# A change to a kernel

A Trainium2 kernel in raw Bass. Each change is traced through the code before it is run; then its result is given, and at the end why.

## The inputs

The reference program's inputs, by name, type and shape:

~~~text
x: float32 [128, 768]
src: int32 [2176]
dst: int32 [2176]
edge_attr_256: float32 [2176, 256]
L0_gnn_Wn: float32 [768, 768]
L0_gnn_bn: float32 [768]
L0_gnn_We: float32 [768, 256]
L0_gnn_be: float32 [768]
L0_gnn_W1: float32 [3, 768, 1536]
L0_gnn_b1: float32 [3, 768]
L0_gnn_ln_g: float32 [3, 768]
L0_gnn_ln_b: float32 [3, 768]
L0_gnn_W2: float32 [3, 768, 768]
L0_gnn_b2: float32 [3, 768]
L0_gnn_Wqkv: float32 [2304, 768]
L0_gnn_bqkv: float32 [2304]
L0_gnn_Wo: float32 [768, 768]
L0_gnn_bo: float32 [768]
L1_gnn_W: float32 [64, 64]
L1_gnn_attn_l: float32 [1, 12, 64]
L1_gnn_attn_r: float32 [1, 12, 64]
L1_gnn_W_res: float32 [64, 64]
L2_gnn_W1: float32 [768, 768]
L2_gnn_att_src1: float32 [768]
L2_gnn_att_dst1: float32 [768]
L2_gnn_b1: float32 [768]
L2_gnn_W2: float32 [768, 768]
L2_gnn_att_src2: float32 [768]
L2_gnn_att_dst2: float32 [768]
L2_gnn_b2: float32 [768]
L3_gnn_W1: float32 [768, 1024]
L3_gnn_a_src1: float32 [4, 256]
L3_gnn_a_dst1: float32 [4, 256]
L3_gnn_b1: float32 [1024]
L3_gnn_g1: float32 [1024]
L3_gnn_be1: float32 [1024]
L3_gnn_Wr1: float32 [768, 1024]
L3_gnn_br1: float32 [1024]
L3_gnn_W2: float32 [1024, 768]
L3_gnn_a_src2: float32 [1, 768]
L3_gnn_a_dst2: float32 [1, 768]
L3_gnn_b2: float32 [768]
L3_gnn_g2: float32 [768]
L3_gnn_be2: float32 [768]
L3_gnn_Wr2: float32 [1024, 768]
L3_gnn_br2: float32 [768]
~~~

## The kernel

This version passes the check below. Parts that the changes do not touch are left out, as marked.

~~~python
import concourse.bass as bass
from concourse import mybir
from contextlib import ExitStack
F32 = mybir.dt.float32
BF16 = mybir.dt.bfloat16
F32R = mybir.dt.float32r
I32 = mybir.dt.int32
ALU = mybir.AluOpType
ACT = mybir.ActivationFunctionType
AX = mybir.AxisListType
P = 128
D = 768
DE = 256
E = 2176
EC = E // P
KC = D // P
HALF = D // 2
HC = 3
LAYERS = 3
H0, DH = 8, 96
H1, O1 = 12, 64
H3, O3 = 4, 256
D3 = H3 * O3
K3 = D3 // P
SLOPE = 0.2
EPS = 1e-5
MASKED = -1e30
UNIT = 1536
REGION = 9
RING = 2 * REGION
# ... lines 31 to 37 stand in the diff
    return (0 if u < U_Q else u // REGION % 2) * REGION * UNIT + u % REGION * UNIT
LATE = [*range(U_V, U_V + 3), *range(U_WO, U_WO + 3), *range(U_G1, U_R1), *range(U_G2, U_END)]
def high_place(u):
    if U_V <= u < U_V + 3:
        return (u - U_V) * UNIT
    if U_WO <= u < U_WO + 3:
# ... lines 44 to 51 left out
ROWS = [
    [("bn", D)] + [("b1", LAYERS * D), ("b2", LAYERS * D)] + [("bo", D), ("c2b", D)],
    [("bqkv", 3 * D), ("g1b", D3), ("g2b", D), ("r2b", D), ("ln2b", D)],
]
ROW_BASE = [0, 32]
ROW_LEN = [sum(n for _, n in g) for g in ROWS]
ROW_COLS = [n // P for n in ROW_LEN]
# ... lines 59 to 65 left out
COL_LNB = COL_LNG + LAYERS * KC
COL_R1B = COL_LNB + LAYERS * KC
COLS = COL_R1B + K3
ATT_AT = {"c1": (0, 2 * D), "c2": (2 * D, 2 * D), "g1": (4 * D, 2 * D3), "g2": (4 * D + 2 * D3, 2 * D)}
CONV = {"c1": 0, "c2": 1, "g1": 2, "g2": 3}
W_START, W_WEIGHTS, W_HOTS, W_NORM, W_PROB, W_BLOCK, W_COPY, W_B1 = 8, 12, 8, 10, 4, 12, 2, 6
# ... lines 72 to 74 left out
def gnn_kernel(nc, x_in, src_in, dst_in, edge_in, stream_in, cols_in, rows_in, blk_in, blka_in, att_in, out):
    ctx = ExitStack()
    with ctx:
# ... lines 78 to 80 left out
        def sem(name):
            if name not in sems:
                sems[name] = ctx.enter_context(nc.semaphore(name))
            return sems[name]
        def sb_under(name, shape, parts):
            with nc.sbuf_tensor(name, shape, F32) as whole:
                pass
            return whole, [sb(*p) for p in parts]
# ... lines 89 to 94 left out
        row3 = sb("row3", [P, max(ROW_LEN)], BF16)
        ones3 = sb("ones3", [P, P], BF16)
        parts = sb("parts", [P, 3, sum(ROW_COLS)], BF16)
        cols = sb("cols", [P, COLS])
        lncol = sb("lncol", [P, 2 * KC])
        warm = sb("warm", [P, 512], BF16)
        ident = sb("ident", [P, P])
        identb = sb("identb", [P, P], BF16)
        onesf = sb("onesf", [P, P])
# ... lines 104 to 106 left out
        cnt = sb("cnt", [P, P])
        cnt_self = sb("cnt_self", [P, P])
        cntT = sb("cntT", [P, P])
        mixT = sb("mixT", [P, P])
        mask1 = sb("mask1", [P, 4, P], BF16)
        mask2 = sb("mask2", [P, 4, P], BF16)
        deg = sb("deg", [P, 1])
        degB = sb("degB", [P, P])
        x = sb("x", [P, D])
        nodes = sb("nodes", [P, D])
        actT = sb("actT", [P, KC, P])
        hidT = sb("hidT", [P, K3, P])
        norm = sb("norm", [P, D3])
        edge_sum = norm[:, 0:DE]
        edge_sumT = norm[:, DE:2 * DE].rearrange("p (k n) -> p k n", k=2)
# ... lines 122 to 133 left out
        blk = sb("blk", [P, 2 * O1])
        blka = sb("blka", [O1, 2 * O1 + 2 * H1])
        wlr = sb("wlr", [P, 2 * H1])
        RG = 2 * H1 * P + 4 * D + 4 * H0 * P - D
        with nc.sbuf_tensor("edge_parts", [P, EC * (2 * P + DE)], F32R) as edge_parts:
# ... lines 139 to 145 left out
        def part(at, n):
            return region[:, at:at + n]
        dst_hot = edge_parts[:, 0:EC * P].rearrange("p (k n) -> p k n", k=EC)
        src_edge = edge_parts[:, EC * P:EC * (2 * P + DE)].rearrange("p (k n) -> p k n", k=EC)
        E0 = (REGION - 3) * UNIT
        features = ring[:, E0:E0 + EC * DE].rearrange("p (k n) -> p k n", k=EC)
        features_low = lows_r[:, E0:E0 + EC * DE].rearrange("p (k n) -> p k n", k=EC)
        assert EC * DE <= 3 * UNIT
        TAIL = EC * (2 * P + DE)
        rows_f, rows_r = part(TAIL, sum(ROW_COLS)), part(TAIL + sum(ROW_COLS), sum(ROW_COLS))
        colf, maskf = part(TAIL + 2 * sum(ROW_COLS), P), part(TAIL + 2 * sum(ROW_COLS) + P, 2 * P)
        assert TAIL + 2 * sum(ROW_COLS) + 3 * P <= RG
        junk = [nodes[:, 0:HALF], nodes[:, HALF:D]]
        w_l = part(0, H1 * P).rearrange("p (h n) -> p h n", h=H1)
        w_r = part(H1 * P, H1 * P).rearrange("p (h n) -> p h n", h=H1)
        A0 = 2 * H1 * P
# ... lines 162 to 164 left out
        e12 = part(A0, H1 * P).rearrange("p (h n) -> p h n", h=H1)
        alphaT12 = part(A0 + H1 * P, H1 * P).rearrange("p (h n) -> p h n", h=H1)
# ... lines 167 to 176 left out
        bank = [ctx.enter_context(nc.psum_tensor(f"bank{i}", [P, 512], F32)) for i in range(8)]
        A, T, G = bank[0:4], bank[4:6], bank[6:8]
        NB = [G[0], G[1], A[0], A[1]]
        scratch = nc.dram_tensor("row_parts", [3, sum(ROW_LEN)], BF16).ap()
        block = ctx.enter_context(nc.Block())
        @block.sync
        def _(sp):
            def load(row, at, j):
                sp.dma_start(ring[:, at:at + UNIT],
                             stream_in[bass.ds(row, 1), :, :].rearrange("o p n -> (o p) n")
                             ).then_inc(sem(f"weights{j}_in"), 16)
            def load_edges(i):
                k = slice(EDGE_CUTS[i], EDGE_CUTS[i + 1])
                sp.dma_start(features[:, k, :], edge_in[:, k, :]).then_inc(sem(f"edges{i}_in"), 16)
# ... lines 191 to 227 stand in the diff
                           2 * l + 1 + (j // 3 if j < 6 else int(j > 6)))
                sp.nop(nofuse=True)
                sp.wait_ge(sem(f"weights{j}_in"), 16 * l + (32 if j < PRELUDE else 16))
                sp.nop(nofuse=True)
            with sp.Fori(0, LAYERS - 1) as l:
                for j in range(REGION):
                    layer_read(l, j)
                    load(l * REGION + (PRELUDE + REGION + j), j * UNIT, j)
            def follow(u):
                j = u % REGION
                sp.wait_ge(sem(f"weights{j}_in"), 16 * (u // REGION - (0 if j < PRELUDE else 1)))
                load(unit_index(u), place(u), j)
            for u in range(U_Q, U_V):
                layer_read(LAYERS - 1, u % REGION)
                load(unit_index(u), place(u), u % REGION)
            load_vectors("c2")
            for u in range(U_C1, U_C2):
                sp.wait_ge(sem(f"weights{u % REGION}_in"), 16 * (U_Q // REGION + (1 if u % REGION < PRELUDE else 0)))
                load(unit_index(u), place(u), u % REGION)
            for u in range(U_V, U_V + 3):
                layer_read(LAYERS - 1, u % REGION)
                load(unit_index(u), place(u), u % REGION)
            for u in range(U_C2, U_C2 + 3):
                follow(u)
            sp.wait_ge(sem("q_proj"), 2)
            for u in range(U_WO, U_WO + 3):
                follow(u)
            sp.wait_ge(sem("v_proj"), 2)
            for u in (*range(U_G1, U_G1 + 3), *range(U_G1 + 6, U_G1 + REGION)):
                follow(u)
            sp.wait_ge(sem("out_proj"), 2)
            for u in range(U_G1 + 3, U_G1 + 6):
                follow(u)
            sp.wait_ge(sem("b1_agg"), 2)
            load_vectors("g1")
            load_vectors("g2")
            sp.dma_start(gain2, att_in[:, GAIN2_AT:GAIN2_AT + D].partition_broadcast(P)).then_inc(sem("gain2_in"), 16)
            sp.wait_ge(sem("c1_proj"), 2)
            sp.wait_ge(sem("c1_watt"), 1)
            for u in range(U_R2 + 1, U_R2 + 3):
                follow(u)
            sp.wait_ge(sem("c2_proj"), 1)
            sp.wait_ge(sem("c2_watt"), 1)
            follow(U_R2 + 3)
            sp.wait_ge(sem("g1_proj"), 2)
            for u in range(U_G1 + REGION, U_R2 + 1):
                follow(u)
            for i in range(2):
                sp.wait_ge(sem("out_ready"), i + 1)
                sp.dma_start(out[:, i * HALF:(i + 1) * HALF], norm[:, i * HALF:(i + 1) * HALF]
                             ).then_inc(sem("out_stored"), 16)
            sp.wait_ge(sem("out_stored"), 32)
        @block.gpsimd
        def _(pool):
# ... lines 282 to 284 left out
            pool.memset(onesf[:, :], 1.0).then_inc(sem("constants"), 1)
# ... lines 286 to 300 left out
            pool.wait_ge(sem("edge_sums"), 1)
# ... lines 302 to 304 left out
            pool.wait_ge(sem("wlr"), 1)
# ... lines 306 to 315 left out
        def _(pe):
            def keep_warm(bank_, n):
                for _ in range(n):
                    pe.matmul(bank_[:, :], warm[:, 0:P], warm[:, :], start=True, stop=True)
            def arrived(u, j):
                pe.wait_ge(sem(f"weights{j}_in"), 16 * (u // REGION + (1 if j < PRELUDE else 0)))
            def add_row(dst, name, at, n, start=False, stop=True):
                g, off = ROW_AT[name]
                b = ROW_BASE[g]
                return pe.matmul(dst[:, 0:n], ones3[b:b + 3, :], row3[b:b + 3, bass.ds(at + off, n)],
                                 start=start, stop=stop)
            def products(u0, bank_, lhsT, chunks, half, w, ks, ready=None, stop=False):
                for k in ks:
                    b = (half * chunks + k) * w
                    u = u0 + b // UNIT
                    if b % UNIT == 0 or k == ks[0]:
                        arrived(u, u % REGION)
                    if ready is not None:
                        ready(k)
                    o = place(u) + b % UNIT
                    mm = pe.matmul(bank_[:, 0:w], lhsT[:, k, :], ring[:, o:o + w],
                                   start=(k == 0), stop=(stop and k == chunks - 1))
                return mm
            def project(u0, banks, lhsT, chunks, done, row=None, at=0, more=None, w=HALF, ready=None):
                for half in range(2):
                    mm = products(u0, banks[half], lhsT, chunks, half, w, range(chunks),
                                  ready if half == 0 else None, stop=row is None)
                    if row is not None:
                        mm = add_row(banks[half], row, at + half * w, w)
# ... lines 345 to 349 left out
            def late_products(u0, bank_, parts_, chunks, half, w, passes=("high", "low"), ready=None, ks=None,
                              stop=False):
                high, low = parts_
                ks = range(chunks) if ks is None else ks
                for which in passes:
                    for k in ks:
                        b = (half * chunks + k) * w
                        u = u0 + b // UNIT
                        wh, wl = high_place(u) + b % UNIT, place(u) + b % UNIT
                        if ready is not None:
                            ready(which, k)
                        if which == "high":
                            if (b % UNIT == 0 or k == ks[0]) and u in LATE:
                                pe.wait_ge(sem("late_low"), LATE.index(u) + 1)
                            elif b % UNIT == 0 or k == ks[0]:
                                layer_unit(LAYERS, u % REGION)
                            pe.matmul(bank_[:, 0:w], high[:, k, :], rounded(wh, w), start=(k == 0), stop=False)
                            mm = pe.matmul(bank_[:, 0:w], high[:, k, :], rounded(wl, w), start=False, stop=False)
                        else:
                            mm = pe.matmul(bank_[:, 0:w], low[:, k, :], rounded(wh, w), start=False,
                                           stop=(stop and k == chunks - 1))
                return mm
            def late_project(u0, banks, parts_, done, row, at, ready=None, more=None):
                for half in range(2):
                    late_products(u0, banks[half], parts_, KC, half, HALF, ready=ready if half == 0 else None)
                    add_row(banks[half], row, at + half * HALF, HALF).then_inc(sem(done), 1)
                    if more is not None:
                        more(half)
            def halves_of_actT(n):
                def ready(k):
                    if k % HC == 0:
                        pe.wait_ge(sem("actT"), n + k // HC)
                return ready
            def transposes(src, banks, done, per=HC, n=KC):
                for c in range(n):
                    mm = pe.transpose(banks[c // per][:, (c % per) * P:(c % per + 1) * P],
# ... lines 386 to 428 stand in the diff
                    o = place(U_WE) + k * D + c * P
                    mm = pe.matmul(A[2 + c // HC][:, (c % HC) * P:(c % HC + 1) * P], ring[:, o:o + P],
# ... lines 431 to 442 stand in the diff
                    ready()
                    if b % UNIT == 0 or k == 0:
                        layer_unit(l, b // UNIT)
                    pe.matmul(bank_[:, 0:HALF], high, highs_r[:, b:b + HALF],
                              start=(k == 0), stop=False)
                    pe.matmul(bank_[:, 0:HALF], high, lows_r[:, b:b + HALF],
                              start=False, stop=False)
                for k, (_, low, _, ready) in enumerate(xs):
                    b = b0 + k * HALF
                    ready()
                    pe.matmul(bank_[:, 0:HALF], low, highs_r[:, b:b + HALF],
                              start=False, stop=False)
                add_row(bank_, *bias).then_inc(sem(done), 1)
            def after(*waits):
                def ready():
                    for name, value in waits:
# ... lines 459 to 475 stand in the diff
                xs += [(agg_high[:, k, :], agg_low[:, k, :],
                        after(*([("agg_high", 2 * l + (1 + k // HC))] if k % HC == 0 else [])),
                        after(*([("agg_low", 2 * l + (1 + k // HC))] if k % HC == 0 else []))) for k in range(KC)]
                for half in range(2):
                    split_products(l, A[half], half * 2 * KC * HALF, xs, ("b1", l * D + half * HALF, HALF),
                                   "hidden_proj")
                keep_warm(A[2], W_NORM)
                for c in range(KC):
                    if c < 2:
                        pe.wait_ge(sem("hidden_norm_a"), 2 * l + (c + 1))
                    if c == HC:
                        pe.wait_ge(sem("hidden_norm_b"), l + 1)
                    pe.transpose(T[c // HC][:, (c % HC) * P:(c % HC + 1) * P], norm[:, c * P:(c + 1) * P],
                                 ident[:, :]).then_inc(sem("hidT_psum"), 1)
                xs = [(hid_high[:, k, :], hid_low[:, k, :],
                       after(("hid_high_a", HC * l + (k + 1)) if k < HC else ("hid_high_b", l + 1)),
                       after(("hid_low", 2 * l + (1 + k // HC)))) for k in range(KC)]
# ... lines 493 to 499 stand in the diff
                for c in range(HC):
                    cc = half * HC + c
                    mm = pe.transpose(T[half][:, c * P:(c + 1) * P], nodes[:, cc * P:(cc + 1) * P], ident[:, :])
                mm.then_inc(sem("actT_psum"), 1)
            late_project(U_Q, A[0:2], (act_high, act_low), "q_proj", "bqkv", 0,
                         lambda which, k: pe.wait_ge(sem("act_" + which), 2 * LAYERS + k // HC + 1)
                         if k % HC == 0 else None)
            project(U_K, A[2:4], actT, KC, "k_proj", "bqkv", D, ready=halves_of_actT(3))
            def head_transposes(src, banks, done):
                for h in range(H0):
                    mm = pe.transpose(banks[h // 4][0:DH, (h % 4) * P:(h % 4 + 1) * P],
                                      src[:, h * DH:(h + 1) * DH], ident[:, :])
# ... lines 512 to 519 left out
            late_project(U_V, G, (act_high, act_low), "v_proj", "bqkv", 2 * D, more=between)
# ... lines 521 to 528 left out
            for b in range(2):
                keep_warm(G[0], W_PROB)
                pe.wait_ge(sem("prob"), b + 1)
                for h in range(4 * b, 4 * b + 4):
                    mm = pe.transpose(T[b][:, (h % 4) * P:(h % 4 + 1) * P], prob[:, h, :], ident[:, :])
# ... lines 534 to 540 left out
            for half in range(2):
                pe.wait_ge(sem("attended"), half + 1)
                for c in range(HC):
                    cc = half * HC + c
                    mm = pe.transpose(G[half][:, c * P:(c + 1) * P], norm[:, cc * P:(cc + 1) * P], ident[:, :])
# ... lines 546 to 548 left out
            def x_transposes(n):
                keep_warm(G[0], W_BLOCK)
                for half in range(2):
                    pe.wait_ge(sem("x_ready"), 2 * n + half + 1)
                    for c in range(HC):
                        cc = half * HC + c
                        mm = pe.transpose(T[half][:, c * P:(c + 1) * P], x[:, cc * P:(cc + 1) * P], ident[:, :])
                    mm.then_inc(sem("actT_psum"), 1)
                keep_warm(G[0], W_COPY)
            x_transposes(0)
            pe.wait_ge(sem("actT"), 6)
# ... lines 560 to 563 left out
            for b in range(3):
                pe.matmul(EB[b][:, :], identb[:, :], mask1[:, :, :].rearrange("p h n -> p (h n)"),
                          start=True, stop=True)
                for h in range(4 * b, 4 * b + 4):
                    o = EB[b][:, (h % 4) * P:(h % 4 + 1) * P]
                    pe.matmul(o, w_l[:, h, :], actT[:, h // 2, :], start=False, stop=True, skip_group_check=True)
                    mm = pe.matmul(o, actT[:, h // 2, :], w_r[:, h, :], start=False, stop=True,
                                   skip_group_check=True)
# ... lines 572 to 620 left out
            def convolve(u0, banks, lhsT, name):
                products(u0, banks[0], lhsT, KC, 0, HALF, range(KC), stop=True).then_inc(sem(name + "_proj"), 1)
# ... lines 623 to 625 left out
                products(u0, banks[1], lhsT, KC, 1, HALF, [KC - 1], stop=True).then_inc(sem(name + "_proj"), 1)
                pe.wait_ge(sem("conv_alphaT"), CONV[name] + 1)
            x_transposes(1)
            pe.wait_ge(sem("actT"), 8)
# ... lines 630 to 640 left out
            for half in range(2):
# ... lines 642 to 644 left out
                add_row(A[half], "c2b", half * HALF, HALF).then_inc(sem("c2_agg"), 1)
            x_transposes(2)
            for half in range(2):
                late_products(U_G1, A[half], (act_high, act_low), KC, half, 512, stop=True, ready=None if half else (
                    lambda which, k: pe.wait_ge(sem("act_" + which), 2 * LAYERS + 3 + k // HC)
                    if k % HC == 0 else None)).then_inc(sem("g1_proj"), 1)
            pe.wait_ge(sem("actT"), 10)
# ... lines 652 to 668 left out
            for half in range(2):
                add_row(T[half], "g1b", half * 512, 512, start=True)
                pe.wait_ge(sem("conv_h"), 2 * CONV["g1"] + half + 1)
                for h in (2 * half, 2 * half + 1):
                    mm = pe.matmul(T[half][:, (h % 2) * O3:(h % 2 + 1) * O3], alphaT4[:, h, :],
                                   h_nat[:, h * O3:(h + 1) * O3], start=False, stop=True, skip_group_check=True)
                mm.then_inc(sem("g1_agg"), 1)
            keep_warm(A[0], W_NORM)
            for c in range(K3):
                if c % 4 == 0:
                    pe.wait_ge(sem("g1_norm"), c // 4 + 1)
                mm = pe.transpose(NB[c // 2][:, (c % 2) * P:(c % 2 + 1) * P], norm[:, c * P:(c + 1) * P],
                                  ident[:, :])
# ... lines 682 to 687 left out
            for half in range(2):
                late_products(U_G2, T[half], deep, K3, half, HALF, ["low"], stop=True, ready=None if half else (
# ... lines 690 to 693 left out
            def residual_rows(half):
                add_row(A[2 + half], "r2b", half * HALF, HALF, stop=False)
                add_row(A[2 + half], "ln2b", half * HALF, HALF).then_inc(sem("r2_proj"), 1)
            second_residual(0, ["high"])
            logits(G[0], 1, "g2")
            second_residual(0, ["low"])
            residual_rows(0)
            second_residual(1, ["high"], range(4))
            alpha_transposes(G[1], 1, "g2")
            second_residual(1, ["low"], range(4))
            pe.wait_ge(sem("conv_alphaT"), CONV["g2"] + 1)
            for i in range(2):
# ... lines 706 to 708 left out
                add_row(A[i], "g2b", i * HALF, HALF).then_inc(sem("g2_agg"), 1)
            second_residual(1, ["high", "low"], range(4, K3))
            residual_rows(1)
        @block.scalar
        def _(act):
            def copy_actT(n):
                for half in range(2):
                    act.wait_ge(sem("actT_psum"), n + half + 1)
                    act.copy(actT[:, half * HC:(half + 1) * HC, :].rearrange("p k n -> p (k n)"),
                             T[half][:, 0:HALF]).then_inc(sem("actT"), 1)
            def high_part(l, j):
                act.wait_ge(sem(f"weights{j}_in"), 16 * l + (32 if j < PRELUDE else 16))
# ... lines 721 to 742 stand in the diff
                    s = slice(half * HC, (half + 1) * HC)
                    act.wait_ge(sem("actT_psum"), 2 * l + (3 + half))
                    act.copy(act_high[:, s, :].rearrange("p k n -> p (k n)"), T[half][:, 0:HALF]
                             ).then_inc(sem("act_high"), 1)
                for half in range(2):
                    s = slice(half * HC, (half + 1) * HC)
                    act.wait_ge(sem("agg_full"), 2 * l + (half + 1))
                    act.copy(agg_high[:, s, :].rearrange("p k n -> p (k n)"),
                             agg_full[:, s, :].rearrange("p k n -> p (k n)")).then_inc(sem("agg_high"), 1)
                for j in range(3, REGION):
                    high_part(l, j)
                act.wait_ge(sem("hidden_proj"), 2 * l + 1)
                act.nop(nofuse=True)
                high_part(l + 1, 0)
                act.wait_ge(sem("ln_shift"), l + 1)
                act.activation(norm[:, HALF:D], A[1][:, 0:HALF], ACT.Identity, bias=mrs[:, 0:1],
                               scale=rstd[:, 0:1]).then_inc(sem("hidden_norm_b"), 1)
                act.wait_ge(sem("lncol"), 2 * l + 2)
                act.wait_ge(sem("hidT_psum"), KC * l + HC)
                for dst, done in ((hid_high, "hid_high_a"), (hidT, "hid_full")):
                    for c in range(HC):
                        act.activation(dst[:, c, :], T[0][:, c * P:(c + 1) * P], ACT.Relu,
                                       bias=lncol[:, KC + c:KC + c + 1], scale=lncol[:, c:c + 1]
                                       ).then_inc(sem(done), 1)
                for j in (1, 2):
                    high_part(l + 1, j)
            with act.Fori(0, LAYERS) as l:
                layer(l)
            def high_copies(n, banks, dst, src_ready, done):
                for half in range(2):
                    act.wait_ge(sem(src_ready), n + half + 1)
                    act.copy(dst[:, half * HC:(half + 1) * HC, :].rearrange("p k n -> p (k n)"),
                             banks[half][:, 0:HALF]).then_inc(sem(done), 1)
            def late_high(u):
                act.wait_ge(sem(f"weights{u % REGION}_in"), 16 * (u // REGION + (1 if u % REGION < PRELUDE else 0)))
                act.copy(rounded(high_place(u), UNIT), ring[:, place(u):place(u) + UNIT]
                         ).then_inc(sem("late_high"), 1)
            high_copies(2 * LAYERS + 2, T, act_high, "actT_psum", "act_high")
            copy_actT(2 * LAYERS + 2)
# ... lines 782 to 784 left out
            for half in range(2):
                act.wait_ge(sem("k_proj"), half + 1)
                act.copy(k_nat[:, half * HALF:(half + 1) * HALF], A[2 + half][:, 0:HALF]).then_inc(sem("k_nat"), 1)
            for u in range(U_WO, U_WO + 3):
                late_high(u)
            for b in range(2):
                act.wait_ge(sem("qT_psum"), b + 1)
                act.copy(qT[0:DH, 4 * b:4 * b + 4, :].rearrange("p h n -> p (h n)"), T[b][0:DH, :]
# ... lines 793 to 797 left out
            for half in range(2):
                act.wait_ge(sem("v_proj"), half + 1)
                act.copy(v_nat[:, half * HALF:(half + 1) * HALF], G[half][:, 0:HALF]).then_inc(sem("v_nat"), 1)
# ... lines 801 to 805 left out
            act.copy(probT[:, 0:4, :].rearrange("p h n -> p (h n)"), T[0][:, :]).then_inc(sem("probT"), 1)
            act.wait_ge(sem("probT_psum"), 2)
            act.copy(probT[:, 4:8, :].rearrange("p h n -> p (h n)"), T[1][:, :]).then_inc(sem("probT"), 1)
# ... lines 809 to 815 left out
            for b in range(3):
# ... lines 817 to 820 left out
                if b < 2:
                    act.wait_ge(sem("ft_psum"), b + 1)
                    act.copy(h_nat[:, b * HALF:(b + 1) * HALF], A[b][:, 0:HALF]).then_inc(sem("ft"), 1)
# ... lines 824 to 831 left out
            def copy_h(banks, w, half, name):
                act.wait_ge(sem(name + "_proj"), half + 1)
                act.copy(h_nat[:, half * w:(half + 1) * w], banks[half][:, 0:w]).then_inc(sem("conv_h"), 1)
# ... lines 835 to 852 left out
            copy_actT(2 * LAYERS + 6)
# ... lines 854 to 858 left out
            for c in range(HC):
                act.wait_ge(sem("c1_agg"), HC)
                act.activation(hidT[:, c, :], T[0][:, c * P:(c + 1) * P], ACT.Relu,
                               bias=cols[:, COL_C1B + c:COL_C1B + c + 1]).then_inc(sem("c1_outT_a"), 1)
# ... lines 863 to 868 left out
            high_copies(2 * LAYERS + 8, T, act_high, "actT_psum", "act_high")
            copy_actT(2 * LAYERS + 8)
# ... lines 871 to 881 left out
            for c in range(K3):
                if c % 2 == 0:
                    act.wait_ge(sem("g1_normT_psum"), c // 2 + 1)
                act.activation(hidT[:, c, :], NB[c // 2][:, (c % 2) * P:(c % 2 + 1) * P], ACT.Relu,
                               bias=cols[:, COL_G1B + c:COL_G1B + c + 1],
                               scale=cols[:, COL_G1G + c:COL_G1G + c + 1]).then_inc(sem("g1_relu"), 1)
# ... lines 888 to 895 left out
        def _(v):
            done = [0]
            def step(ins):
                done[0] = done[0] + 1
                ins.then_inc(sem("vector_step"), 1)
                v.wait_ge(sem("vector_step"), done[0])
# ... lines 902 to 907 stand in the diff
            cb = colf[:, :].unsqueeze(1).broadcast_to([P, EC, P])
            v.tensor_tensor(dst_hot, edge_f[:, EC:2 * EC].unsqueeze(2).broadcast_to([P, EC, P]), cb,
# ... lines 910 to 926 stand in the diff
                v.wait_ge(sem("weight_high"), REGION * l + (j + 1))
# ... lines 928 to 946 stand in the diff
            for i, m in enumerate((mask1, mask2)):
                v.tensor_copy(m[:, :, :], maskf[:, i * P:(i + 1) * P].unsqueeze(1).broadcast_to([P, 4, P])
                              ).then_inc(sem("masks"), 1)
            v.wait_ge(sem("blk_in"), 16)
            v.wait_ge(sem("bd_zero"), 1)
            for i in range(2):
# ... lines 953 to 960 stand in the diff
            for c in range(KC):
                if c % HC == 0:
                    v.wait_ge(sem("edge_proj"), c // HC + 1)
                ins = v.scalar_tensor_tensor(edge_term[:, c, :], degB[:, :], cols[:, COL_BE + c:COL_BE + c + 1],
                                             A[2 + c // HC][:, (c % HC) * P:(c % HC + 1) * P], ALU.mult, ALU.add)
            ins.then_inc(sem("edge_term"), 1)
            v.wait_ge(sem("edge_term"), 1)
            def row_variance():
                step(v.bn_aggr(mv[:, :], stats[:, :]))
                v.tensor_scalar(veps[:, :], mv[:, 1:2], EPS, None, ALU.add).then_inc(sem("ln_var"), 1)
# ... lines 971 to 973 left out
            def normalise(dst, src):
                return v.tensor_scalar(dst, src, mv[:, 0:1], rstd[:, 0:1], ALU.subtract, ALU.mult)
# ... lines 976 to 979 left out
            def low_copies(n, banks, high, low, high_ready, done):
                for half in range(2):
                    v.wait_ge(sem(high_ready), n + half + 1)
                    v.tensor_tensor(half_of(low, half), banks[half][:, 0:HALF], half_of(high, half).bitcast(F32),
                                    ALU.subtract).then_inc(sem(done), 1)
            def layer(l):
                v.tensor_copy(lncol[:, 0:KC], cols[:, bass.ds(l * KC + COL_LNG, KC)]).then_inc(sem("lncol"), 1)
                v.tensor_copy(lncol[:, KC:2 * KC], cols[:, bass.ds(l * KC + COL_LNB, KC)]).then_inc(sem("lncol"), 1)
                for half in range(2):
                    v.wait_ge(sem("agg_psum"), 2 * l + (half + 1))
                    v.tensor_tensor(half_of(agg_full, half), G[half][:, 0:HALF], half_of(edge_term, half), ALU.add
                                    ).then_inc(sem("agg_full"), 1)
                low_part(l, 2)
                for half in range(2):
                    v.wait_ge(sem("act_high"), 2 * l + (1 + half))
                    v.tensor_tensor(half_of(act_low, half), T[half][:, 0:HALF],
                                    half_of(act_high, half).bitcast(F32),
                                    ALU.subtract).then_inc(sem("act_low"), 1)
                for half in range(2):
                    v.wait_ge(sem("agg_high"), 2 * l + (half + 1))
                    v.tensor_tensor(half_of(agg_low, half), half_of(agg_full, half),
                                    half_of(agg_high, half).bitcast(F32), ALU.subtract).then_inc(sem("agg_low"), 1)
                for j in (3, 4, 5):
                    low_part(l, j)
                for half in range(2):
                    v.wait_ge(sem("hidden_proj"), 2 * l + (half + 1))
                    step(v.bn_stats(stats[:, 6 * half:6 * half + 6], A[half][:, 0:HALF]))
                    if half == 0:
                        low_part(l, 6)
                        low_part(l, 7)
                v.nop(nofuse=True)
                step(v.bn_aggr(mv[:, :], stats[:, :]))
                v.tensor_scalar(veps[:, :], mv[:, 1:2], EPS, None, ALU.add).then_inc(sem("ln_var"), 1)
# ... lines 1013 to 1019 left out
                for c in range(HC):
                    cc = HC + c
# ... lines 1022 to 1027 left out
                v.tensor_tensor(half_of(hid_low, 0), half_of(hidT, 0), half_of(hid_high, 0).bitcast(F32),
                                ALU.subtract).then_inc(sem("hid_low"), 1)
# ... lines 1030 to 1034 left out
                for half in range(2):
# ... lines 1036 to 1038 left out
                    v.tensor_tensor(nh, A[2 + half][:, 0:HALF], nh, ALU.add).then_inc(sem("nodes"), 1)
            LINKS = 4
            at = done[0]
# ... lines 1042 to 1050 left out
            def weigh(name, u0, blocks=range(2 * KC)):
                v.wait_ge(sem(name + "_att_in"), 16)
                for b in blocks:
# ... lines 1054 to 1058 left out
                    at = place(u) + b * HALF % UNIT
# ... lines 1060 to 1069 left out
                v.tensor_tensor(watt[name][:, :, 0:DST + 1:DST].rearrange("p k i -> p i k"), wpart[:, :, 0, :],
                                wpart[:, :, 1, :], ALU.add).then_inc(sem(name + "_watt"), 1)
                v.wait_ge(sem(name + "_watt"), 1)
            low_part(LAYERS, 2)
            v.wait_ge(sem("actT"), 4)
            low_copies(2 * LAYERS, T, act_high, act_low, "act_high", "act_low")
            v.wait_ge(sem("nodes"), 2 * LAYERS + 2)
            step(v.tensor_tensor(x[:, :], x[:, :], nodes[:, :], ALU.add))
            v.wait_ge(sem("actT_psum"), 2 * LAYERS + 4)
# ... lines 1079 to 1098 left out
            for b in range(2):
# ... lines 1100 to 1102 left out
                v.tensor_tensor(prob[:, 4 * b:4 * b + 4, :], sc,
                                small[:, 16 + 4 * b:20 + 4 * b].unsqueeze(2).broadcast_to([P, 4, P]),
                                ALU.subtract).then_inc(sem("score_shift"), 1)
# ... lines 1106 to 1162 left out
            def attention(heads, name, guard, in_logits=(), in_exponentials=()):
# ... lines 1164 to 1170 left out
                else:
                    ins = v.tensor_tensor(diag4[:, :, :], ident[:, :].unsqueeze(1).broadcast_to([P, heads, P]),
# ... lines 1173 to 1179 left out
                v.tensor_reduce(small[:, 8:8 + heads], e, AX.X, ALU.max, negate=True).then_inc(sem("conv_max"), 1)
# ... lines 1181 to 1195 left out
            def terms_of(heads, name, w):
                v.wait_ge(sem(name + "_att_in"), 16)
                o = 2 * w // heads if heads > 1 else w
                for half in range(2):
                    v.wait_ge(sem("conv_h"), 2 * CONV[name] + half + 1)
                    for i in range(2):
                        for h in range(w // o):
                            at = half * (w // o) + h
# ... lines 1204 to 1214 left out
            for c in range(HC):
                cc = HC + c
# ... lines 1217 to 1223 left out
            v.wait_ge(sem("actT"), 10)
# ... lines 1225 to 1243 left out
            for half in range(2):
# ... lines 1245 to 1248 left out
                v.tensor_tensor(deep_low[:, 4 * half:4 * half + 4, :].rearrange("p k n -> p (k n)"),
                                norm[:, half * 512:(half + 1) * 512],
                                deep_high[:, 4 * half:4 * half + 4, :].rearrange("p k n -> p (k n)").bitcast(F32),
                                ALU.subtract).then_inc(sem("deep_low"), 1)
# ... lines 1253 to 1266 left out
            for half in range(2):
                s = slice(half * HALF, (half + 1) * HALF)
                ins = v.scalar_tensor_tensor(norm[:, s], A[half][:, 0:HALF], mv[:, 0:1], gain2[:, s],
                                             ALU.subtract, ALU.mult)
            step(ins)
            v.wait_ge(sem("ln_rstd"), LAYERS + 5)
# ... lines 1273 to 1282 left out
def _np_inputs(inputs):
# ... lines 1284 to 1301 left out
    cols = np.concatenate([columns(a[n]) for n in ("L0_gnn_be", "L2_gnn_b1", "L3_gnn_g1", "L3_gnn_be1",
# ... lines 1303 to 1310 left out
    blk = np.concatenate([wt, wt], axis=0)
    blka = np.concatenate([W, W, a["L1_gnn_attn_l"][0].T, a["L1_gnn_attn_r"][0].T], axis=1)
# ... lines 1313 to 1331 left out
~~~

## The check

Each version is built for the chip and then run in the instruction-level simulator with its race detector on. The run must end, and the outputs must be finite and agree with the reference within bounds. A version can fail by a data race, a semaphore race, a deadlock, NaN or inf, wrong values, a read of memory that it has not written, or a refusal by the build. The simulator fills memory that was never written with NaN and refuses most reads of bytes that still belong to an earlier tile.

## Change 1, to the kernel above

~~~diff
--- before.py
+++ after.py
@@ -31,7 +31,8 @@
 U_WN, U_WE, U_LAYER, U_Q, U_K, U_V, U_WO, U_C1, U_C2 = 0, 3, 9, 36, 39, 42, 45, 48, 51
 U_G1, U_R1, U_G2, U_R2, U_END = 54, 58, 62, 66, 70
 PRELUDE = 4
-EDGE_CUTS = [0, EC // 2, EC]
+EDGE_CUTS = [0, 6, 12, EC]
+EDGE_PARTS = len(EDGE_CUTS) - 1
 def place(u):
     if u < PRELUDE:
         return (RING - PRELUDE + u) * UNIT
@@ -191,37 +192,25 @@
             def load_vectors(name):
                 at, n = ATT_AT[name]
                 sp.dma_start(att[name], att_in[:, at:at + n].partition_broadcast(P)).then_inc(sem(name + "_att_in"), 16)
+            sp.dma_start(x[:, :], x_in).then_inc(sem("x_in"), 16)
+            load(0, place(0), 0)
             sp.dma_start(edge_idx[:, EC:2 * EC], dst_in).then_inc(sem("dst_in"), 16)
             sp.dma_start(edge_idx[:, 0:EC], src_in).then_inc(sem("src_in"), 16)
-            sp.dma_start(x[:, :], x_in).then_inc(sem("x_in"), 16)
-            load_edges(0)
-            load(0, place(0), 0)
-            sp.dma_start(rows_f, rows_in).then_inc(sem("rows_in"), 16)
-            load_edges(1)
             load(1, place(1), 1)
-            sp.wait_ge(sem("row_parts"), 1)
-            at = col = 0
-            for g in range(2):
-                for j in range(3):
-                    sp.dma_start(scratch[j, at:at + ROW_LEN[g]].rearrange("(p c) -> p c", c=ROW_COLS[g]),
-                                 parts[:, j, col:col + ROW_COLS[g]]).then_inc(sem("row_scratch"), 16)
-                at += ROW_LEN[g]
-                col += ROW_COLS[g]
             load(2, place(2), 2)
-            sp.wait_ge(sem("row_scratch"), 96)
-            for g in range(2):
-                sp.dma_start(row3[ROW_BASE[g]:ROW_BASE[g] + 3, 0:ROW_LEN[g]],
-                             scratch[:, g * ROW_LEN[0]:g * ROW_LEN[0] + ROW_LEN[g]]).then_inc(sem("rows_ready"), 16)
-            load(3, place(3), 3)
-            sp.dma_start(cols[:, :], cols_in).then_inc(sem("cols_in"), 16)
-            sp.dma_start(blka[:, :], blka_in).then_inc(sem("blka_in"), 16)
-            sp.dma_start(blk[:, :], blk_in).then_inc(sem("blk_in"), 16)
+            for i in range(EDGE_PARTS):
+                load_edges(i)
             for j in range(REGION):
                 if j < PRELUDE:
                     sp.wait_ge(sem(f"weights{j}_in"), 16)
                 if j == REGION - 3:
                     sp.wait_ge(sem("edge_sums"), 1)
                 load(PRELUDE + j, j * UNIT, j)
+                if j == 0:
+                    load(3, place(3), 3)
+                    sp.dma_start(cols[:, :], cols_in).then_inc(sem("cols_in"), 16)
+                    sp.dma_start(blka[:, :], blka_in).then_inc(sem("blka_in"), 16)
+                    sp.dma_start(blk[:, :], blk_in).then_inc(sem("blk_in"), 16)
             load_vectors("c1")
             def layer_read(l, j):
                 sp.wait_ge(sem("hidden_proj" if j < 6 else "update_proj"),
@@ -386,43 +375,70 @@
                                       src[:, c * P:(c + 1) * P], ident[:, :])
                     if c % per == per - 1:
                         mm.then_inc(sem(done), 1)
+            def edge_counts():
+                for k in range(EC):
+                    mm = pe.matmul(G[0][:, 0:P], dst_hot[:, k, :], src_edge[:, k, 0:P], start=(k == 0), stop=True,
+                                   skip_group_check=True)
+                mm.then_inc(sem("cnt_psum"), 1)
             def edge_sums(i, low=False):
                 for k in range(EDGE_CUTS[i], EDGE_CUTS[i + 1]):
-                    o, moving = (P, features_low) if low else (0, src_edge)
-                    mm = pe.matmul(G[0][:, o:P + DE], dst_hot[:, k, :], moving[:, k, :],
+                    mm = pe.matmul(A[2][:, 0:DE], dst_hot[:, k, :],
+                                   features_low[:, k, :] if low else src_edge[:, k, P:P + DE],
                                    start=(k == 0 and not low), stop=True, skip_group_check=True)
                 return mm
+            def edge_highs(i):
+                pe.wait_ge(sem("features_high"), i + 1)
+                edge_sums(i)
+            def edge_lows(i):
+                pe.wait_ge(sem("features_low"), i + 1)
+                return edge_sums(i, low=True)
             pe.wait_ge(sem("warm"), 1)
             keep_warm(A[3], W_START)
             pe.wait_ge(sem("x_in"), 16)
             pe.wait_ge(sem("ident"), 1)
             transposes(x, T, "actT_psum")
             keep_warm(A[3], W_WEIGHTS)
-            products(U_WN, A[0], actT, KC, 0, HALF, range(4), halves_of_actT(1))
-            keep_warm(A[3], W_HOTS)
-            for i in range(2):
-                pe.wait_ge(sem("one_hots"), 2)
-                pe.wait_ge(sem("features_high"), i + 1)
-                edge_sums(i)
-            for i in range(2):
-                pe.wait_ge(sem("features_low"), i + 1)
-                mm = edge_sums(i, low=True)
-            mm.then_inc(sem("edge_sums"), 1)
-            products(U_WN, A[0], actT, KC, 0, HALF, range(4, KC))
             pe.wait_ge(sem("constants"), 2)
-            pe.wait_ge(sem("rows_ready"), 32)
-            add_row(A[0], "bn", 0, HALF).then_inc(sem("node_proj"), 1)
+            for half in range(2):
+                products(U_WN, A[half], actT, KC, half, HALF, range(KC), None if half else halves_of_actT(1))
+            for half in range(2):
+                pe.wait_ge(sem("rows_ready"), 32)
+                add_row(A[half], "bn", half * HALF, HALF).then_inc(sem("node_proj"), 1)
+            pe.wait_ge(sem("one_hots"), 2)
+            edge_counts()
+            edge_highs(0)
+            edge_highs(1)
+            edge_lows(0)
             pe.wait_ge(sem("cnt"), 1)
-            pe.transpose(T[0][:, 0:P], cnt[:, :], ident[:, :]).then_inc(sem("graph_T"), 1)
+            pe.transpose(G[1][:, 0:P], cnt[:, :], ident[:, :]).then_inc(sem("graph_T"), 1)
+            edge_lows(1)
+            edge_highs(2)
+            pe.wait_ge(sem("cntT"), 1)
+            pe.matmul(A[3][:, 0:P], onesf[:, :], cntT[:, :], start=True, stop=True)
+            pe.wait_ge(sem("blka_in"), 16)
+            pe.matmul(A[3][:, P:P + 2 * H1], blka[:, 0:P], blka[:, P:P + 2 * H1], start=True, stop=True
+                      ).then_inc(sem("wlr_psum"), 1)
+            edge_lows(2).then_inc(sem("edge_sums"), 1)
+            def fronts(l):
+                for half in range(2):
+                    pe.wait_ge(sem("nodes"), 2 * l + (half + 1))
+                    for c in range(HC):
+                        cc = half * HC + c
+                        mm = pe.transpose(T[half][:, c * P:(c + 1) * P], nodes[:, cc * P:(cc + 1) * P], ident[:, :])
+                    mm.then_inc(sem("actT_psum"), 1)
+                    for c in range(HC):
+                        cc = half * HC + c
+                        mm = pe.matmul(G[half][:, c * P:(c + 1) * P], nodes[:, cc * P:(cc + 1) * P], mixT[:, :],
+                                       start=True, stop=True)
+                    mm.then_inc(sem("agg_psum"), 1)
+            pe.wait_ge(sem("mixT"), 1)
+            fronts(0)
             pe.wait_ge(sem("edge_sum"), 1)
-            pe.transpose(T[1][:, 0:P], edge_sum[:, 0:P], ident[:, :])
-            pe.transpose(T[1][:, P:2 * P], edge_sum[:, P:2 * P], ident[:, :]).then_inc(sem("graph_T"), 1)
-            products(U_WN, A[1], actT, KC, 1, HALF, range(KC))
-            add_row(A[1], "bn", HALF, HALF).then_inc(sem("node_proj"), 1)
-            pe.wait_ge(sem("cntT"), 1)
-            pe.wait_ge(sem("nodes"), 1)
-            pe.matmul(A[0][:, 0:P], onesf[:, :], cntT[:, :], start=True, stop=True).then_inc(sem("deg_rows"), 1)
+            pe.transpose(A[1][:, 0:P], edge_sum[:, 0:P], ident[:, :])
+            pe.transpose(A[1][:, P:2 * P], edge_sum[:, P:2 * P], ident[:, :]).then_inc(sem("graph_T"), 1)
             pe.wait_ge(sem("edge_sumT"), 1)
+            pe.wait_ge(sem("degB"), 1)
+            pe.wait_ge(sem("wlr"), 1)
             arrived(U_WE, U_WE)
             for c in range(KC):
                 for k in range(2):
@@ -431,12 +447,6 @@
                                    edge_sumT[:, k, :], start=(k == 0), stop=(k == 1))
                 if c % HC == HC - 1:
                     mm.then_inc(sem("edge_proj"), 1)
-            pe.wait_ge(sem("blka_in"), 16)
-            pe.wait_ge(sem("degB"), 1)
-            pe.matmul(A[0][:, 0:2 * H1], blka[:, 0:P], blka[:, P:P + 2 * H1], start=True, stop=True
-                      ).then_inc(sem("wlr_psum"), 1)
-            pe.wait_ge(sem("mixT"), 1)
-            pe.wait_ge(sem("wlr"), 1)
             def split_products(l, bank_, b0, xs, bias, done):
                 for k, (high, _, ready, _) in enumerate(xs):
                     b = b0 + k * HALF
@@ -459,17 +469,6 @@
                         pe.wait_ge(sem(name), value)
                 return ready
             def layer(l):
-                for half in range(2):
-                    pe.wait_ge(sem("nodes"), 2 * l + (half + 1))
-                    for c in range(HC):
-                        cc = half * HC + c
-                        mm = pe.transpose(T[half][:, c * P:(c + 1) * P], nodes[:, cc * P:(cc + 1) * P], ident[:, :])
-                    mm.then_inc(sem("actT_psum"), 1)
-                    for c in range(HC):
-                        cc = half * HC + c
-                        mm = pe.matmul(G[half][:, c * P:(c + 1) * P], nodes[:, cc * P:(cc + 1) * P], mixT[:, :],
-                                       start=True, stop=True)
-                    mm.then_inc(sem("agg_psum"), 1)
                 xs = [(act_high[:, k, :], act_low[:, k, :],
                        after(*([("act_high", 2 * l + (1 + k // HC))] if k % HC == 0 else [])),
                        after(*([("act_low", 2 * l + (1 + k // HC))] if k % HC == 0 else []))) for k in range(KC)]
@@ -493,7 +492,9 @@
                 for half in range(2):
                     split_products(l, A[2 + half], (2 * 2 * KC + half * KC) * HALF, xs,
                                    ("b2", l * D + half * HALF, HALF), "update_proj")
-            with pe.Fori(0, LAYERS) as l:
+            layer(0)
+            with pe.Fori(1, LAYERS) as l:
+                fronts(l)
                 layer(l)
             for half in range(2):
                 pe.wait_ge(sem("nodes"), 2 * LAYERS + half + 1)
@@ -721,22 +722,33 @@
                 act.nop(nofuse=True)
                 u = slice(j * UNIT, (j + 1) * UNIT)
                 act.copy(highs_r[:, u], ring[:, u]).then_inc(sem("weight_high"), 1)
+            act.dma_start(rows_f, rows_in).then_inc(sem("rows_in"), 16)
             copy_actT(0)
-            for i in range(2):
+            act.wait_ge(sem("row_parts"), 1)
+            at = col = 0
+            for g in range(2):
+                act.dma_start(scratch[:, at:at + ROW_LEN[g]].rearrange("j (p c) -> p j c", c=ROW_COLS[g]),
+                              parts[:, :, col:col + ROW_COLS[g]]).then_inc(sem("row_scratch"), 16)
+                at += ROW_LEN[g]
+                col += ROW_COLS[g]
+            act.wait_ge(sem("row_scratch"), 32)
+            for g in range(2):
+                act.dma_start(row3[ROW_BASE[g]:ROW_BASE[g] + 3, 0:ROW_LEN[g]],
+                              scratch[:, g * ROW_LEN[0]:g * ROW_LEN[0] + ROW_LEN[g]]).then_inc(sem("rows_ready"), 16)
+            for i in range(EDGE_PARTS):
                 k = slice(EDGE_CUTS[i], EDGE_CUTS[i + 1])
                 act.wait_ge(sem(f"edges{i}_in"), 16)
                 act.copy(src_edge[:, k, P:P + DE], features[:, k, :]).then_inc(sem("features_high"), 1)
-            act.wait_ge(sem("cnt"), 1)
-            act.copy(edge_sum[:, :], G[0][:, P:P + DE]).then_inc(sem("edge_sum"), 1)
+            high_part(0, 0)
+            act.wait_ge(sem("wlr_psum"), 1)
+            act.copy(degB[:, :], A[3][:, 0:P]).then_inc(sem("degB"), 1)
+            act.copy(wlr[:, :], A[3][:, P:P + 2 * H1]).then_inc(sem("wlr"), 1)
+            act.wait_ge(sem("edge_sums"), 1)
+            act.copy(edge_sum[:, :], A[2][:, 0:DE]).then_inc(sem("edge_sum"), 1)
             act.wait_ge(sem("graph_T"), 2)
-            act.copy(edge_sumT[:, :, :].rearrange("p k n -> p (k n)"), T[1][:, 0:2 * P]
+            act.copy(edge_sumT[:, :, :].rearrange("p k n -> p (k n)"), A[1][:, 0:2 * P]
                      ).then_inc(sem("edge_sumT"), 1)
-            high_part(0, 0)
             high_part(0, 1)
-            act.wait_ge(sem("deg_rows"), 1)
-            act.copy(degB[:, :], A[0][:, 0:P]).then_inc(sem("degB"), 1)
-            act.wait_ge(sem("wlr_psum"), 1)
-            act.copy(wlr[:, :], A[0][:, 0:2 * H1]).then_inc(sem("wlr"), 1)
             high_part(0, 2)
             def layer(l):
                 for half in range(2):
@@ -902,6 +914,12 @@
             v.wait_ge(sem("iotas"), 2)
             v.tensor_scalar(ident[:, :], iota_i[:, 0:P], 0.0, None, ALU.is_equal).then_inc(sem("ident"), 1)
             step(v.tensor_copy(colf[:, :], iota_i[:, P:2 * P]))
+            v.wait_ge(sem("rows_in"), 16)
+            step(v.tensor_copy(parts[:, 0, :], rows_f[:, :]))
+            step(v.tensor_tensor(rows_r[:, :], rows_f[:, :], parts[:, 0, :], ALU.subtract))
+            step(v.tensor_copy(parts[:, 1, :], rows_r[:, :]))
+            step(v.tensor_tensor(rows_f[:, :], rows_r[:, :], parts[:, 1, :], ALU.subtract))
+            v.tensor_copy(parts[:, 2, :], rows_f[:, :]).then_inc(sem("row_parts"), 1)
             v.wait_ge(sem("src_in"), 16)
             v.wait_ge(sem("dst_in"), 16)
             step(v.tensor_copy(edge_f[:, :], edge_idx[:, :]))
@@ -910,17 +928,6 @@
                             ALU.is_equal).then_inc(sem("one_hots"), 1)
             v.tensor_tensor(src_edge[:, :, 0:P], edge_f[:, 0:EC].unsqueeze(2).broadcast_to([P, EC, P]), cb,
                             ALU.is_equal).then_inc(sem("one_hots"), 1)
-            v.wait_ge(sem("rows_in"), 16)
-            step(v.tensor_copy(parts[:, 0, :], rows_f[:, :]))
-            step(v.tensor_tensor(rows_r[:, :], rows_f[:, :], parts[:, 0, :], ALU.subtract))
-            step(v.tensor_copy(parts[:, 1, :], rows_r[:, :]))
-            step(v.tensor_tensor(rows_f[:, :], rows_r[:, :], parts[:, 1, :], ALU.subtract))
-            v.tensor_copy(parts[:, 2, :], rows_f[:, :]).then_inc(sem("row_parts"), 1)
-            for i in range(2):
-                k = slice(EDGE_CUTS[i], EDGE_CUTS[i + 1])
-                v.wait_ge(sem("features_high"), i + 1)
-                v.tensor_tensor(features_low[:, k, :], features[:, k, :], src_edge[:, k, P:P + DE].bitcast(F32),
-                                ALU.subtract).then_inc(sem("features_low"), 1)
             v.wait_ge(sem("ident"), 1)
             v.tensor_copy(identb[:, :], ident[:, :]).then_inc(sem("identb"), 1)
             def low_part(l, j):
@@ -928,19 +935,29 @@
                 u = slice(j * UNIT, (j + 1) * UNIT)
                 v.tensor_tensor(lows_r[:, u], ring[:, u], highs_r[:, u].bitcast(F32), ALU.subtract
                                 ).then_inc(sem("weight_low"), 1)
-            v.wait_ge(sem("edge_sums"), 1)
-            v.tensor_copy(cnt[:, :], G[0][:, 0:P]).then_inc(sem("cnt"), 1)
-            v.wait_ge(sem("cnt"), 1)
-            step(v.tensor_reduce(deg[:, :], cnt[:, :], AX.X, ALU.add))
+            def feature_low(i):
+                k = slice(EDGE_CUTS[i], EDGE_CUTS[i + 1])
+                v.wait_ge(sem("features_high"), i + 1)
+                v.tensor_tensor(features_low[:, k, :], features[:, k, :], src_edge[:, k, P:P + DE].bitcast(F32),
+                                ALU.subtract).then_inc(sem("features_low"), 1)
             def copy_nodes(half):
                 v.wait_ge(sem("node_proj"), half + 1)
                 v.tensor_copy(nodes[:, half * HALF:(half + 1) * HALF], A[half][:, 0:HALF]).then_inc(sem("nodes"), 1)
+            feature_low(0)
             copy_nodes(0)
+            copy_nodes(1)
+            v.wait_ge(sem("cnt_psum"), 1)
+            v.tensor_copy(cnt[:, :], G[0][:, 0:P]).then_inc(sem("cnt"), 1)
+            feature_low(1)
+            v.wait_ge(sem("cnt"), 1)
+            step(v.tensor_reduce(deg[:, :], cnt[:, :], AX.X, ALU.add))
             v.wait_ge(sem("graph_T"), 1)
-            v.tensor_copy(cntT[:, :], T[0][:, 0:P]).then_inc(sem("cntT"), 1)
+            v.tensor_copy(cntT[:, :], G[1][:, 0:P]).then_inc(sem("cntT"), 1)
             v.wait_ge(sem("cntT"), 1)
+            feature_low(2)
             v.scalar_tensor_tensor(mixT[:, :], ident[:, :], deg[:, 0:1], cntT[:, :], ALU.mult, ALU.add
                                    ).then_inc(sem("mixT"), 1)
+            low_part(0, 0)
             step(v.tensor_tensor(cnt_self[:, :], cnt[:, :], ident[:, :], ALU.add))
             step(v.tensor_scalar(maskf[:, 0:P], cnt[:, :], 0.5, MASKED, ALU.is_lt, ALU.mult))
             step(v.tensor_scalar(maskf[:, P:2 * P], cnt_self[:, :], 0.5, MASKED, ALU.is_lt, ALU.mult))
@@ -953,8 +970,6 @@
                 for q in range(2):
                     v.tensor_copy(bd[q * O1:(q + 1) * O1, i * P + q * O1:i * P + (q + 1) * O1],
                                   blk[q * O1:(q + 1) * O1, i * O1:(i + 1) * O1]).then_inc(sem("bd"), 1)
-            copy_nodes(1)
-            low_part(0, 0)
             low_part(0, 1)
             v.wait_ge(sem("cols_in"), 16)
             v.wait_ge(sem("degB"), 1)
~~~

### Trace

1. Hunks in diff order.
 - Constants: `EDGE_CUTS = [0, 6, 12, EC]` with EC = 17, and `EDGE_PARTS` = 3.
 - SP: new load order. The row traffic leaves this queue, units 0 to 2 go ahead of the three edge loads, and unit 3, cols, blka and blk are issued inside j == 0.
 - PE prologue: counts go to G[0], feature sums to A[2], the cnt transpose to G[1], degree and wlr to A[3], the edge_sum transposes to A[1]. `fronts` is split from `layer`, and the two products of U_WN run together.
 - PE: the old wlr matmul and its waits are removed, the front is removed from `layer`, and the loop becomes `layer(0)` plus `Fori(1, LAYERS)`.
 - Act: row DMAs, three feature copies, new bank sources, `high_part(0, 0)` earlier.
 - Vector: row split earlier; `feature_low` interleaved with nodes, cnt and cntT; `low_part(0, 0)` earlier.

2. Edge slices. Trips are k = 0..5, 6..11 and 12..16. SP increments `edges0_in` to `edges2_in`, one DMA each. Act waits for each at 16 and increments `features_high` to 1, 2, 3. Vector `feature_low(i)` waits for i+1 and increments `features_low` to 1, 2, 3. All 17 slices are covered, and each PE read sits behind its own count.

3. Are ring bytes overwritten too soon? E0 = 6·1536 = 9216, and features end at 9216 + 4352 = 13568, inside ring units 6 to 8. SP loads j = 0..5 at 0..9215, and for j = 6 waits `edge_sums` ≥ 1. That increment is on the last matmul of `edge_lows(2)`. Every act copy and vector subtract of features precedes it through `features_low` 3. Prelude units sit at 14 to 17, that is 21504 and up. The declarations of `highs_r` and `lows_r` are left out. Only their first units are touched earlier than before, by `high_part(0, 0)` and `low_part(0, 0)`; the printed lines show no clash.

4. Weight semaphores. `weights0_in` gets 16 from load(0). SP waits 16, then issues load(4), so the two are never in flight together. `weights3_in` gets load(3) at j == 0, and SP waits 16 at j == 3. Act `high_part(0, 0)` wants 32, which is exactly both. PE `arrived(0..2)` wants 16 each. Counts agree.

5. Rows path. Act issues the `rows_in` DMA, vector waits 16 and splits with `step` between dependents, then increments `row_parts`. Act waits for it and writes scratch: `"j (p c) -> p j c"` gives [128, 3, 54] and then [128, 3, 44], matching `parts[:, :, col:col+c]`. Two DMAs make 32, and `row_scratch` waits 32. Two reads into row3 make `rows_ready` 32, and PE waits 32. Only full totals are awaited; the Trainium skill's DMA page warns that a smaller count can be met early when DMAs in flight share a semaphore. Act-issued DMAs without a cast are allowed there too.

6. Node products. Half 0 passes `halves_of_actT(1)`, so k = 0 waits actT 1 and k = 3 waits 2; half 1 needs none. For half 1, k = 0 gives b = 2304, unit 1 at offset 768; k = 2 gives 3072, unit 2; both call `arrived`. A[0] and A[1] each have one start at k = 0, and `add_row` closes them. The `constants` wait is now before the edge sums. The pool line for onesf precedes its wait on `edge_sums`, but the second increment is in left-out lines; nothing printed shows it behind that wait.

7. Accumulation in A[2]. Order: highs 0, highs 1, lows 0, lows 1, highs 2, lows 2. Start holds only at k = 0 of the highs. The PSUM page says a starting matmul clears bits over its bank; the interleaved starts go to G[1] and A[3], other banks. So the sum survives. G[0] counts start once at k = 0 and take 17 matmuls.

8. Could the prologue's waits form a cycle?
 - Vector: `feature_low(0)` needs only act; `copy_nodes` needs `node_proj`, which needs rows_ready, issued by act before its features.
 - PE then runs the counts and highs 0 and 1. Lows 0 needs features_low 1, already ahead in vector. `cnt` follows from `cnt_psum`.
 - Vector `feature_low(1)` satisfies lows 1. graph_T 1 precedes lows 1 on PE, so vector reaches `cntT` and `feature_low(2)`.
 - PE's `cntT` and `blka_in` waits precede lows 2; blka is issued by SP at j == 0, before SP's own wait on edge_sums.
 - Act: `high_part(0, 0)`, then `wlr_psum`, then `edge_sums`, then graph_T 2. PE reaches graph_T 2 after mixT, which vector writes before `low_part(0, 0)`.
 - Vector `low_part(0, 1)` needs weight_high 2, after act's edge_sumT; PE needs nothing from that vector point to reach graph_T 2. `bd_zero` comes from left-out pool lines.
 No cycle appears.

9. PSUM reuse, bank by bank.
 - T[0], T[1]: x transposes are read by `copy_actT(0)`; PE waited actT 2 in the products before `fronts(0)`.
 - G[0]: vector's cnt read ends with `cnt`, which PE waits for. G[1]: read for cntT, and PE waits `cntT`.
 - A[1]: `copy_nodes(1)` makes nodes 2, awaited in `fronts(0)` half 1 before the edge_sum transposes. `layer(0)` restarts A[1] only after `edge_sumT`.
 - A[2], A[3]: `edge_proj` writes them after `edge_sum`, `degB` and `wlr`, each incremented by the act reader concerned.
 - A[0]: restarted in `layer(0)` after nodes 1.
 - A[3] degree and wlr: one increment on the second matmul covers both, because matmuls complete in program order by the TensorE page. The second start in that bank clears bits, not data, and nothing adds there later.
 No two engines meet on a bank.

10. SBUF reuse. edge_sum is `norm[:, 0:256]` and edge_sumT is `norm[:, 256:512]`. Act writes the first after edge_sums, PE transposes after `edge_sum`, act writes the second after graph_T 2. Layer writes to norm follow hidden_proj, which is behind edge_proj on PE. maskf lies at 9028..9283, beyond edge_parts' 8704, so writing it before edge_sums leaves the hot arrays alone. Pool waits for edge_sums, then wlr, before its left-out writes, so wlr finishing early does not release it early.

11. Vector neighbours. `deg` is stepped before mixT reads it, `cntT` and `cnt` are waited for after their copies, and `colf` is stepped. `feature_low(2)` between the cntT wait and mixT touches neither operand.

12. Loop split. actT_psum is 2 after x and 4 after `fronts(0)`; act at l = 0 waits 3 and 4. agg_psum is 1, 2. For l = 1, nodes ≥ 3, 4 and actT_psum reaches 6, matching 2l+3+half = 5, 6. l = 2 ends at 8, and the tail makes 10. Sequence 0, `Fori(1, 3)` gives three layers in the old order. With integer l, `bass.ds(at + off, n)` gets integers, as in `late_project`. `keep_warm(A[2])` in `layer(0)` follows agg_high, which follows `edge_term`, so vector's read of A[2] is over.

13. Removed waits: `deg_rows` has no remaining printed waiter; the old six-DMA total of 96 went with its increments; one_hots 2 is still waited for before the counts. New operands are PE to PSUM, act and vector from PSUM, all legal; no new SBUF tensor appears.

14. Weighing: no printed fault was found. The riskiest access is PE's edge_proj write into A[2] and A[3] over data act has just read; `pe.wait_ge(sem("degB"), 1)`, the wlr wait and the edge_sum wait close it. Residual doubt rests on the left-out pool lines and buffer aliases. The forecast is a pass.

Verdict before the run: it passes the check (chance of passing: 85 in 100).

### Result

The version passed the check.

## Why change 1 passed

A near version failed with a data race:

~~~text
PsumBankConflict: PSUM bank conflict (core 0): DVE READ(bank2) and the earlier PE WRITE(bank2) both use PSUM bank 2, partitions 0-31, and nothing orders them: the earlier instruction is PE instruction #75 and engine DVE is only synchronized with PE instructions through #57.
Prior Instruction I-456 :  PE Matmult out=[dt.float32@bank2_set+128:[[512, 128], [1, 256]]] in=[dt.float32r@lows_set+10496:[[13824, 128], [1, 256]], dt.float32r@edge_parts_set+640:[[8704, 128], [1, 128]]] start_tensor_calc=False stop_tensor_calc=True tile_size=(128, 128) tile_position=(0, 0) 
[cut]
~~~

From that version to this one:

~~~diff
--- before.py
+++ after.py
@@ -378,10 +378,10 @@
             def edge_counts():
                 for k in range(EC):
-                    mm = pe.matmul(A[2][:, 0:P], dst_hot[:, k, :], src_edge[:, k, 0:P], start=(k == 0), stop=True,
+                    mm = pe.matmul(G[0][:, 0:P], dst_hot[:, k, :], src_edge[:, k, 0:P], start=(k == 0), stop=True,
                                    skip_group_check=True)
                 mm.then_inc(sem("cnt_psum"), 1)
             def edge_sums(i, low=False):
                 for k in range(EDGE_CUTS[i], EDGE_CUTS[i + 1]):
-                    mm = pe.matmul(A[2][:, P:P + DE], dst_hot[:, k, :],
+                    mm = pe.matmul(A[2][:, 0:DE], dst_hot[:, k, :],
                                    features_low[:, k, :] if low else src_edge[:, k, P:P + DE],
                                    start=(k == 0 and not low), stop=True, skip_group_check=True)
@@ -411,11 +411,11 @@
             edge_lows(0)
             pe.wait_ge(sem("cnt"), 1)
-            pe.transpose(A[3][:, P:2 * P], cnt[:, :], ident[:, :]).then_inc(sem("graph_T"), 1)
+            pe.transpose(G[1][:, 0:P], cnt[:, :], ident[:, :]).then_inc(sem("graph_T"), 1)
             edge_lows(1)
             edge_highs(2)
             pe.wait_ge(sem("cntT"), 1)
-            pe.matmul(A[3][:, 0:P], onesf[:, :], cntT[:, :], start=True, stop=True).then_inc(sem("deg_rows"), 1)
+            pe.matmul(A[3][:, 0:P], onesf[:, :], cntT[:, :], start=True, stop=True)
             pe.wait_ge(sem("blka_in"), 16)
-            pe.matmul(A[3][:, 2 * P:2 * P + 2 * H1], blka[:, 0:P], blka[:, P:P + 2 * H1], start=True, stop=True
+            pe.matmul(A[3][:, P:P + 2 * H1], blka[:, 0:P], blka[:, P:P + 2 * H1], start=True, stop=True
                       ).then_inc(sem("wlr_psum"), 1)
             edge_lows(2).then_inc(sem("edge_sums"), 1)
@@ -741,10 +741,9 @@
                 act.copy(src_edge[:, k, P:P + DE], features[:, k, :]).then_inc(sem("features_high"), 1)
             high_part(0, 0)
-            act.wait_ge(sem("deg_rows"), 1)
+            act.wait_ge(sem("wlr_psum"), 1)
             act.copy(degB[:, :], A[3][:, 0:P]).then_inc(sem("degB"), 1)
-            act.wait_ge(sem("wlr_psum"), 1)
-            act.copy(wlr[:, :], A[3][:, 2 * P:2 * P + 2 * H1]).then_inc(sem("wlr"), 1)
+            act.copy(wlr[:, :], A[3][:, P:P + 2 * H1]).then_inc(sem("wlr"), 1)
             act.wait_ge(sem("edge_sums"), 1)
-            act.copy(edge_sum[:, :], A[2][:, P:P + DE]).then_inc(sem("edge_sum"), 1)
+            act.copy(edge_sum[:, :], A[2][:, 0:DE]).then_inc(sem("edge_sum"), 1)
             act.wait_ge(sem("graph_T"), 2)
             act.copy(edge_sumT[:, :, :].rearrange("p k n -> p (k n)"), A[1][:, 0:2 * P]
@@ -949,10 +948,10 @@
             copy_nodes(1)
             v.wait_ge(sem("cnt_psum"), 1)
-            v.tensor_copy(cnt[:, :], A[2][:, 0:P]).then_inc(sem("cnt"), 1)
+            v.tensor_copy(cnt[:, :], G[0][:, 0:P]).then_inc(sem("cnt"), 1)
             feature_low(1)
             v.wait_ge(sem("cnt"), 1)
             step(v.tensor_reduce(deg[:, :], cnt[:, :], AX.X, ALU.add))
             v.wait_ge(sem("graph_T"), 1)
-            v.tensor_copy(cntT[:, :], A[3][:, P:2 * P]).then_inc(sem("cntT"), 1)
+            v.tensor_copy(cntT[:, :], G[1][:, 0:P]).then_inc(sem("cntT"), 1)
             v.wait_ge(sem("cntT"), 1)
             feature_low(2)
~~~

The easiest place to break is the PSUM bank that holds the edge counts. After `mm.then_inc(sem("cnt_psum"), 1)` PE runs straight on into `edge_highs(0)`, `edge_highs(1)` and `edge_lows(0)`, and waits for `cnt` only afterwards. Vector's count copy therefore runs beside those matmuls.

It is safe because `edge_counts` writes `G[0]` (bank 6) while `edge_sums` writes `A[2]` (bank 2). PE next touches `G[0]` in `fronts(0)`, after `pe.wait_ge(sem("cnt"), 1)`.

The near version put counts in `A[2][:, 0:P]` and sums in `A[2][:, P:P + DE]`: disjoint columns, one bank. The message names the pair. `bank2_set+128` is the sums' output; `lows_set+10496` is 9216 + 5·256 and `edge_parts_set+640` is 5·128, so it is k = 5, the last matmul of `edge_lows(0)`. DVE is synchronized through PE #57, and 12 highs plus 6 lows make #75.

The deciding rule is in the message and the Trainium skill's PSUM page: two engines on one bank and quadrant need ordering, whatever the columns.

The near version likely held a second such pair (not run that far): act read `A[3]` for `degB` after `deg_rows` while the blka matmul could write `A[3]`. Here act waits for `wlr_psum`, on the later matmul.

On a chip. No chip run of this version is shown, and a pass in the simulator leaves that open.

The trace in hindsight. Step 9 decided it, with step 7: counts in `G[0]`, sums in `A[2]`, and every reuse of a bank behind its reader's increment. It also closed the shared degree and wlr bank.

A false phrase, in step 9: "nothing adds there later". `edge_proj` adds into `A[3]` with `start=(k == 0)`: c = 3, 4, 5 at k = 1, three adding matmuls, each after its own start, so the conclusion stands.

Step 14 named `edge_proj` as the riskiest access; the near run shows the count copy was the tighter one.

Step 10's "before its left-out writes" rested on unseen pool lines, some of them between the two pool waits. Steps 3, 6 and 8 also leaned on left-out lines. The pass settles these for the simulator only.

To carry over. When a change lets PE keep issuing matmuls while another engine evacuates an earlier PSUM result, check that the two use different banks or that a wait orders them; disjoint columns of one bank are not enough.
